# A change to a kernel

A Trainium2 kernel in raw Bass. Each change is traced through the code before it is run; then its result is given, and at the end why.

## The inputs

From the reference program:

~~~python
kernel_name = 'mk_gnn_preln_d2_gnn_r32_e559c8'
~~~

The reference program's inputs, by name, type and shape:

~~~text
x: float32 [512, 1024]
src: int32 [8192]
dst: int32 [8192]
edge_weight: float32 [8192]
L0_gnn_W_hh: float32 [2048, 1024]
L0_gnn_b_hh: float32 [1024]
L0_gnn_W_oo: float32 [2048, 1024]
L0_gnn_b_oo: float32 [1024]
L0_gnn_W_ho: float32 [2048, 1024]
L0_gnn_b_ho: float32 [1024]
L0_gnn_W_a: float32 [1024, 1]
L0_gnn_b_a: float32 [1]
L0_gnn_W_hn: float32 [2048, 1024]
L0_gnn_b_hn: float32 [1024]
L0_gnn_W_on: float32 [2048, 1024]
L0_gnn_b_on: float32 [1024]
L1_gnn_W: float32 [1024, 1024]
L1_gnn_b: float32 [1024]
~~~

## The kernel

This version passes the check below. Parts that the changes do not touch are left out, as marked.

~~~python
from contextlib import ExitStack
import concourse.bass as bass
from concourse import mybir
from concourse.alu_op_type import AluOpType as ALU
# ... lines 5 to 15 stand in the diff
    first = 16
# ... lines 17 to 23 left out
        self.eng, self.sem, self.n = eng, sem, 0
# ... lines 25 to 28 left out
def build(nc, x, src, dst, edge_w, W_hh, b_hh, W_oo, b_oo, W_ho, b_ho, W_a, b_a, W_hn, b_hn, W_on, b_on,
          W_1, b_1, out):
    N, D = x.shape
    E = src.shape[0]
    B, K, T = N // P, D // P, E // P
    H = D // 2
    CT = 8
    NC = T // CT
    CE = CT * P
    RUNS = tile_order(T)
    TE = T - TILE_HH
    kind_of = lambda i: 0 if i < T - TILE_OO else 1
    kinds = [(W_ho, b_ho), (W_oo, b_oo)]
    UNITS = 2 * len(kinds)
    C_TOP = K * UNITS
    C_HH = C_TOP + 2 * K
    C_BOT = C_HH + 2 * K
    C_L1 = C_BOT + 2 * K
    C_END = C_L1 + K
    def chunk_rows(c):
        if c < C_TOP:
            u, k = c // K, c % K
            w, row = kinds[u // 2][0], (u % 2) * D + k * P
        elif C_HH <= c < C_BOT:
            w, row = W_hh, (c - C_HH) * P
        elif c < C_L1:
            bottom = c >= C_BOT
            q, k = (c - (C_BOT if bottom else C_TOP)) // K, c % K
            w, row = (W_hn if bool(q) != bottom else W_on), bottom * D + k * P
        else:
            w, row = W_1, (c - C_L1) * P
# ... lines 60 to 66 stand in the diff
                n *= d
            at = place[0] if over is None else over
            t = nc.alloc_sbuf_tensor_at(name, shape, dt, offset=at)
            if over is None:
                place[0] += (n + 31) // 32 * 32
                assert place[0] <= nc.sbuf_usable_end, (name, place[0])
            return t, at
        def sem(name):
# ... lines 75 to 84 stand in the diff
        pair_size = 2 * (3 + 1) * N * 2
# ... lines 86 to 108 stand in the diff
        pair_row, _ = sb("pair_row", [1, 3, T // 2], F32, over=at)
        nibble, _ = sb("nibble", [1, T // 8, 4], F32, over=at + 3 * T // 2 * 4)
        ident, _ = sb("ident", [P, P], F32)
        node_no, _ = sb("node_no", [P, N], F16)
        zeros, _ = sb("zeros", [P, P], BF16)
        ids_f, _ = sb("ids_f", [P, 3, T], F32)
        ids_i, _ = sb("ids_i", [P, 2, T], I32)
        node_id, _ = sb("node_id", [P, B], F32)
        w_part, _ = sb("w_part", [P, 3, T], F32)
        pair_end, _ = sb("pair_end", [P, T], BF16)
        tile_lo, _ = sb("tile_lo", [T, 2], F32)
        pair_word, _ = sb("pair_word", [1, T // 8], I32)
        w_col, at = sb("w_col", [P, T, 4], BF16)
        part16, _ = sb("part16", [P, T], BF16)
        rest, _ = sb("rest", [P, T], F32, over=at)
        at_w = at
        logit, at = sb("logit", [P, T], F32)
        ex, _ = sb("ex", [P, T], F32, over=at)
        lb, _ = sb("lb", [P, T], F32)
        lifted, _ = sb("lifted", [P, 2, 32], F32)
        liftT, _ = sb("liftT", [P, 2, 32], F32)
        me, _ = sb("me", [P, T], F32, over=at_w + T * 4)
        ba_rep, _ = sb("ba_rep", [P, 1], F32)
        ones_f, _ = sb("ones_f", [P, 1], F32)
        nhalf, _ = sb("nhalf", [P, B], F32)
        stats, _ = sb("stats", [P, B, 2, 6], F32)
# ... lines 135 to 141 stand in the diff
        wsum, _ = sb("wsum", [P, B], F32)
        w_out, _ = sb("w_out", [P, B], F32)
        f_dst, _ = sb("f_dst", [P, B], F32)
        f_src, _ = sb("f_src", [P, B], F32)
        rden, _ = sb("rden", [P, B], F32)
        mx, _ = sb("mx", [P, B], F32)
        mrest, _ = sb("mrest", [P, B], F32)
        mpart, _ = sb("mpart", [P, B, 3], BF16)
        table = [[nc.dram_tensor(f"table{k}{s}", [N, D], F32, kind="Internal").ap() for s in range(2)]
# ... lines 151 to 163 stand in the diff
        consts = sem("consts"); own = sem("dve_step"); consts2 = sem("pool_consts_own")
        idsf_ready = sem("idsf_ready"); idsT_ready = sem("idsT_ready"); ids_ready = sem("ids_ready")
# ... lines 166 to 172 stand in the diff
        wsum_ready = sem("wsum_ready"); wdeg_ready = sem("wdeg_ready"); fac_ready = sem("fac_ready")
        mpart_ready = sem("mpart_ready"); me_done = sem("me_done"); arg_ready = sem("arg_ready"); ex_ready = sem("ex_ready")
        adjT_hi_done = sem("adjT_hi_done"); adjT_lo_done = sem("adjT_lo_done")
# ... lines 176 to 182 stand in the diff
        def bank_ready(eng, unit, j):
# ... lines 184 to 189 left out
            elif unit == TOP:
                if j in (1, 7):
                    eng.wait_ge(chunk_used, first + (2 * K if j == 1 else K))
                else:
                    eng.wait_ge(bank_done, before + (j - 1 if j > 1 else 6))
            elif j == (3 if unit == HH else 7):
# ... lines 196 to 210 stand in the diff
        block = ctx.enter_context(nc.Block())
        AB = ((0, 0), (0, 1), (1, 0))
        fT, wS, hn, adjT = (fT_hi, fT_lo), (w_hi, w_lo), (hn_hi, hn_lo), (adjT_hi, adjT_lo)
        @block.sync
        def _(sp):
            for b in range(B):
                sp.dma_start(xf[:, b, :], x[b * P:(b + 1) * P, :]).then_inc(x_in[b], 16)
            for a, arr in enumerate((src, dst, edge_w)):
                tgt = ids_row[:, a, :] if a < 2 else ids_rowf[:, a, :]
# ... lines 220 to 240 stand in the diff
                    e = 8 * u + j
# ... lines 242 to 278 stand in the diff
            pool.iota(node_no[:, :], [[1, N]], base=0, channel_multiplier=0,
# ... lines 280 to 289 left out
            def power(n, dst_t, src_t, ready, done):
                pool.wait_ge(ready, n)
# ... lines 292 to 338 stand in the diff
                pool.wait_ge(adj_done, T // 2 + pair - (RING - 1))
# ... lines 340 to 345 left out
        def _(act):
            def dst_rep_load(c):
                i0 = c * CT
                for p0, t0, n in RUNS:
# ... lines 350 to 360 stand in the diff
                act.activation(xf[:, b, :], xf[:, b, :], ACT.Relu).then_inc(h_ready, 1)
            hi(1)
            for f in range(K):
# ... lines 364 to 415 stand in the diff
                if first_pair + pair >= RING:
# ... lines 417 to 423 left out
                part = pick_src[slot][:, tiles[0]:2, :]
# ... lines 425 to 437 left out
            for pair in range(EARLY, T // 2):
                pick(pair, (1,), T // 2)
                if pair % CT == CT - 1:
                    act.wait_ge(h_back, 16)
                    b = pair // CT
                    act.activation(hn_hi[:, b, :], hf[:, b, :], ACT.Copy).then_inc(hn_hi_done, 1)
# ... lines 444 to 479 stand in the diff
            def norm_stats(blocks, arrived=None):
                for b in blocks:
                    if arrived is not None:
                        dve.wait_ge(arrived[b], 16)
                    for n in range(2):
                        ins = dve.bn_stats(stats[:, b, n, :], xf[:, b, n * H:(n + 1) * H])
# ... lines 486 to 500 stand in the diff
                                  ALU.mult).then_inc(h_pre, 1)
# ... lines 502 to 532 left out
            for f in range(K):
                dve.wait_ge(fT_hi_done, f + 1)
                dve.tensor_tensor(fT_lo[:, f, :], bank[f][:, :], fT_hi[:, f, :].bitcast(F32), ALU.subtract
# ... lines 536 to 543 stand in the diff
                dve.wait_ge(edge_done, min(z, TE))
                if c == NC - 1:
                    dve.wait_ge(hh_logits, TILE_HH)
                step(dve.tensor_scalar(lb[:, a:z], logit[:, a:z], ba_rep[:, 0:1], None, ALU.add))
                step(dve.tensor_scalar(lifted[:, c % 2, 0:CT], lb[:, a:z], BIG, None, ALU.add))
                if c >= 2:
                    dve.wait_ge(lift_out, 16 * 4 * (c - 1))
                dve.transpose(liftT[:, c % 2, :], lifted[:, c % 2, :]).then_inc(lift_ready, 1)
            def chunk_max(c):
                dve.wait_ge(lift_in, 16 * (c + 1))
# ... lines 554 to 560 stand in the diff
                dve.wait_ge(bias_in[kind % 2], 16 * (kind // 2 + 1))
# ... lines 562 to 600 stand in the diff
                    bank_ready(dve, TOP, j)
                    dve.tensor_tensor(xf[:, m, n * H:(n + 1) * H], bank[j][:, :],
                                      bias[:, 0 if m < BLOCK_H else 1, n * H:(n + 1) * H], ALU.add).then_inc(evac, 1)
            def low_of_edges(side):
                for g in range(K // 2):
                    dve.wait_ge(hh_hi_done, side * (K // 2) + g + 1)
# ... lines 607 to 640 stand in the diff
                if first_pair + pair >= RING:
                    dve.wait_ge(adj_done, first_pair + pair - (RING - 1))
                lo_b, hi_b = dve.snap((word >> (4 * k)) & 3), dve.snap((word >> (4 * k + 2)) & 3)
                with dve.Fori(lo_b, hi_b + 1) as b:
                    for r in range(2):
                        t = pair * 2 + r
                        dve.scalar_tensor_tensor(pick_dst[slot][:, r, :, bass.ds(b * P, P)],
                                                 node_no[:, None, bass.ds(b * P, P)].broadcast_to([P, 3, P]),
                                                 ids_f[:, 1, t:t + 1], parts[:, :, t:t + 1].broadcast_to([P, 3, P]),
# ... lines 650 to 665 stand in the diff
# ... lines 666 to 675 left out
            for b in range(B):
# ... lines 677 to 683 stand in the diff
            step(dve.tensor_scalar(deg_out[:, :], sums[:, :, 0], 1.0, None, ALU.max))
            step(dve.tensor_reduce(mrest[:, :], sums[:, :, 1:4], AX.X, ALU.add))
            step(dve.tensor_scalar(mrest[:, :], mrest[:, :], TINY, None, ALU.max))
            dve.tensor_tensor(w_out[:, :], mrest[:, :], deg_out[:, :], ALU.mult).then_inc(wdeg_ready, 1)
            dve.wait_ge(fac_ready, 1)
            for b in range(B):
# ... lines 690 to 696 stand in the diff
# ... lines 697 to 709 left out
            for b in range(B):
                dve.tensor_scalar(adj[:, b, :], bank[b][:, :], rden[:, b:b + 1], None, ALU.mult).then_inc(adj_ready, 1)
            def low_of(dst_t, s, psum, hi_t, hi_sem, hi_n, done):
                dve.wait_ge(hi_sem, hi_n)
# ... lines 714 to 728 stand in the diff
                for n in range(2):
                    j, a, z = 2 * m + n, n * H, (n + 1) * H
# ... lines 731 to 743 left out
            def second_h_lo(m):
                dve.wait_ge(hn_hi_done, B + m + 1)
                dve.scalar_tensor_tensor(hn_lo[:, m, :], hf[:, m, :], 0.0, hn_hi[:, m, :].bitcast(F32), ALU.max,
# ... lines 747 to 754 stand in the diff
                root(m)
# ... lines 756 to 776 stand in the diff
# ... lines 777 to 815 left out
            for k in range(K):
                chunk(C_TOP + k, k, k % 4, range(2, 8), 8 * UNITS - 8)
            for k in range(K):
# ... lines 819 to 825 stand in the diff
                    else:
                        pe.wait_ge(hh_lo_done, g + 1)
                    for i in range(2):
# ... lines 829 to 835 stand in the diff
            for k in range(2 * K):
                if k == K - 2:
                    transpose_edges(1)
                side = k // K
# ... lines 840 to 896 left out
# ... lines 897 to 903 stand in the diff
# ... lines 904 to 968 left out
~~~

## The check

Each version is built for the chip and then run in the instruction-level simulator with its race detector on. The run must end, and the outputs must be finite and agree with the reference within bounds. A version can fail by a data race, a semaphore race, a deadlock, NaN or inf, wrong values, a read of memory that it has not written, or a refusal by the build. The simulator fills memory that was never written with NaN and refuses most reads of bytes that still belong to an earlier tile.

## Change 1, to the kernel above

~~~diff
--- before.py
+++ after.py
@@ -5,11 +5,13 @@
 ACT = mybir.ActivationFunctionType
 AX = mybir.AxisListType
 F32, F32R, BF16, F16 = mybir.dt.float32, mybir.dt.float32r, mybir.dt.bfloat16, mybir.dt.float16
-F8, I32 = mybir.dt.float8e4, mybir.dt.int32
+F8, U8, I32 = mybir.dt.float8e4, mybir.dt.uint8, mybir.dt.int32
 P = 128
 EPS = 1e-5
 TINY = 1e-30
 BIG = float(2 ** 20)
+MARK = 64.0
+MARK_F8 = 2.0
 TILE_HH, TILE_OO = 2, 12
 BLOCK_H = 1
 def tile_order(T):
@@ -60,7 +62,7 @@
         return w[row:row + P, :]
     with ExitStack() as ctx:
         place = [(nc.sbuf_base + 31) // 32 * 32]
-        size = {F32: 4, F32R: 4, I32: 4, BF16: 2, F16: 2, F8: 1}
+        size = {F32: 4, F32R: 4, I32: 4, BF16: 2, F16: 2, U8: 1}
         def sb(name, shape, dt, over=None):
             n = size[dt]
             for d in shape[1:]:
@@ -75,10 +77,14 @@
             return ctx.enter_context(nc.semaphore(name))
         banks = ctx.enter_context(nc.psum_tensor("banks", [P, 8 * H], F32))
         bank = [banks[:, i * H:(i + 1) * H] for i in range(8)]
-        xf, _ = sb("xf", [P, B, D], F32)
+        xf, at = sb("xf", [P, B, D], F32)
+        STAGE = 8
+        stage, _ = sb("stage", [P, STAGE, H], F32, over=at)
         fT_hi, _ = sb("fT_hi", [P, K, N], F32R)
         fT_lo, _ = sb("fT_lo", [P, K, N], F32R)
-        w_raw, _ = sb("w_raw", [P, 2, D], F32)
+        SLOTS = 4
+        w_raw, at = sb("w_raw", [P, SLOTS, D], F32)
+        out_stage, _ = sb("out_stage", [P, 8, H], F32, over=at)
         w_hi, at = sb("w_hi", [P, 4, D], F32R)
         w_lo, _ = sb("w_lo", [P, 4, D], F32R)
         RING = 4
@@ -86,23 +92,23 @@
         pick_dst = [sb(f"pick_dst{r}", [P, 2, 3, N], BF16, over=at + r * pair_size)[0] for r in range(RING)]
         pick_src = [sb(f"pick_src{r}", [P, 2, N], BF16, over=at + r * pair_size + 2 * 3 * N * 2)[0]
                     for r in range(RING)]
-        member, at = sb("member", [P, B, E], BF16)
+        member, at = sb("member", [P, B, E], U8)
         hn_hi, _ = sb("hn_hi", [P, B, D], F32R, over=at)
         hn_lo, _ = sb("hn_lo", [P, B, D], F32R, over=at + B * D * 4)
         hf, _ = sb("hf", [P, B, D], F32, over=at + 2 * B * D * 4)
         adjwT, _ = sb("adjwT", [P, B, N], F32, over=at + 3 * B * D * 4)
-        ROWS = 6
-        rows, at = sb("rows", [P, ROWS, D], F32)
-        dst_rep, _ = sb("dst_rep", [P, ROWS, CE], I32, over=at)
-        adjT_hi, _ = sb("adjT_hi", [P, B, N], F32R, over=at)
-        adjT_lo, _ = sb("adjT_lo", [P, B, N], F32R, over=at + B * N * 4)
-        stage, at = sb("stage", [P, 4, H], F32)
-        h_edge, _ = sb("h_edge", [P, TILE_HH, D], F32, over=at)
+        ROWS, REPS = 5, 6
+        rows, at = sb("rows", [P, ROWS, 2, D], F32)
+        dst_rep, _ = sb("dst_rep", [P, REPS, CE], I32, over=at)
+        adjT_hi, _ = sb("adjT_hi", [P, B, N], F32R, over=at + ROWS * 2 * D * 4 - 2 * B * N * 4)
+        adjT_lo, _ = sb("adjT_lo", [P, B, N], F32R, over=at + ROWS * 2 * D * 4 - B * N * 4)
+        h_edge, at = sb("h_edge", [P, 2, TILE_HH, D], F32)
         adj, _ = sb("adj", [P, B, N], F32, over=at)
         wa_rep, _ = sb("wa_rep", [P, D], F32)
         bias, at = sb("bias", [P, 2, D], F32)
         masked, _ = sb("masked", [P, CE], BF16, over=at + D * 4)
         lift, at = sb("lift", [P, CE], F32)
+        tally, _ = sb("tally", [P, E // 2], U8, over=at)
         ids_row, _ = sb("ids_row", [T, 2, P], I32, over=at)
         ids_rowf, _ = sb("ids_rowf", [T, 3, P], F32, over=at + 2 * P * 4)
         e_part, at = sb("e_part", [P, 3, T], F32)
@@ -135,7 +141,7 @@
         mv, _ = sb("mv", [P, B, 2], F32)
         veps, _ = sb("veps", [P, B], F32)
         rstd, _ = sb("rstd", [P, B], F32)
-        count, _ = sb("count", [P, B, NC], F32)
+        count, _ = sb("count", [P, B, 2], F32)
         cmax, _ = sb("cmax", [P, B, NC], F32)
         deg_in, _ = sb("deg_in", [P, B], F32)
         deg_out, _ = sb("deg_out", [P, B], F32)
@@ -151,13 +157,13 @@
                  for k in range(3)]
         h_row = nc.dram_tensor("h_row", [N, D], F32, kind="Internal").ap()
         lift_row = nc.dram_tensor("lift_row", [NC, CT, P], F32, kind="Internal").ap()
-        h_out = sem("h_out"); hh_in = [sem(f"hh_in{r}") for r in range(TILE_HH)]; hhT_ready = sem("hhT_ready"); hh_hi_done = sem("hh_hi_done"); hh_lo_done = sem("hh_lo_done"); hh_logits = sem("hh_logits"); h_back = sem("h_back")
+        h_out = sem("h_out"); hh_in = [[sem(f"hh_in{side}{r}") for r in range(TILE_HH)] for side in range(2)]; hhT_ready = sem("hhT_ready"); hh_hi_done = sem("hh_hi_done"); hh_lo_done = sem("hh_lo_done"); hh_logits = sem("hh_logits"); h_back = sem("h_back")
         words_ready = sem("words_ready"); x_in = [sem(f"x_in{b}") for b in range(B)]
         ids_in = sem("ids_in"); wa_in = sem("wa_in")
-        dst_in = [sem(f"dst_in{s}") for s in range(ROWS)]
+        dst_in = [sem(f"dst_in{s}") for s in range(REPS)]
         bias_in = [sem(f"bias_in{s}") for s in range(2)]
-        w_in = [sem(f"w_in{s}") for s in range(2)]
-        stored = [sem(f"stored{s}") for s in range(4)]
+        w_in = [sem(f"w_in{s}") for s in range(SLOTS)]
+        stored = [sem(f"stored{s}") for s in range(STAGE)]
         row_in = [sem(f"row_in{s}") for s in range(ROWS)]
         hi_done = sem("hi_done"); lo_done = sem("lo_done"); chunk_used = sem("chunk_used")
         bank_done = sem("bank_done"); evac = sem("evac")
@@ -166,7 +172,7 @@
         var_ready = sem("var_ready"); rstd_ready = sem("rstd_ready")
         h_pre = sem("h_pre"); h_ready = sem("h_ready"); hT_ready = sem("hT_ready")
         fT_hi_done = sem("fT_hi_done"); fT_lo_done = sem("fT_lo_done")
-        member_done = sem("member_done"); edge_done = sem("edge_done")
+        member_done = sem("member_done"); count_done = sem("count_done"); edge_done = sem("edge_done")
         lift_ready = sem("lift_ready"); lift_out = sem("lift_out"); lift_in = sem("lift_in"); max_done = sem("max_done")
         pair_ready = sem("pair_ready"); odd_ready = sem("odd_ready"); even_ready = sem("even_ready"); own_act = sem("act_step"); adj_done = sem("adj_done"); adj_full = sem("adj_full")
         adj_ready = sem("adj_ready"); adjT_done = sem("adjT_done"); adjwT_ready = sem("adjwT_ready")
@@ -176,7 +182,7 @@
         hn_hi_done = sem("hn_hi_done"); hn_lo_done = sem("hn_lo_done")
         z_done = sem("z_done"); x_again = sem("x_again")
         x2_step = sem("x2_step"); t_ready = sem("t_ready"); out_ready = sem("out_ready")
-        out_stored = [sem(f"out_stored{s}") for s in range(4)]
+        out_stored = sem("out_stored")
         TOP, HH, BOT, L1 = UNITS, UNITS + 1, UNITS + 2, UNITS + 3
         first_chunk = {TOP: C_TOP, HH: C_HH, BOT: C_BOT, L1: C_L1}
         done_before = {TOP: 7 * UNITS, HH: 7 * UNITS + 6, BOT: 7 * UNITS + 9, L1: 7 * UNITS + 15}
@@ -196,15 +202,32 @@
                 eng.wait_ge(chunk_used, first + (2 * K if unit == HH else K))
             else:
                 eng.wait_ge(bank_done, before + j + 1)
-        MIX = 34
+        MIX = 48
+        EDGES_BY = [0] * C_BOT
+        for c in range(20, C_BOT):
+            if c < 28:
+                n = 2 * (c - 19)
+            elif c < 36:
+                n = 16 + min(2 * (c - 27), 13 + (c - 34))
+            elif c < C_HH:
+                n = 30 + min(c - 35, 10)
+            else:
+                n = min(40 + (c - C_HH + 1) // 2, MIX)
+            EDGES_BY[c] = n
+        LIFT_AFTER = (24, 28, 33, 38, 46, C_HH + 15)
+        SEND_AFTER = (26, 30, 34, 40, 47, C_HH + 15)
+        FETCH_AFTER = (27, 31, 36, 42, C_HH, C_HH + 15)
+        MAX_AFTER = (29, 34, 38, 45, C_HH + 8)
         def pairs_after(i):
-            return range(i, i + 1) if i < TE - MIX - 1 else range(i, T // 2)
+            return range(2 * i, 2 * i + 2) if i < TE - MIX - 1 else range(2 * i, T // 2)
+        SP_LIFT = 6
         def send_lift(eng, c):
             eng.wait_ge(lift_ready, c + 1)
             for a in range(0, P, 32):
                 eng.dma_start(lift_row[c, :, a:a + 32], liftT[a:a + CT, c % 2, :]).then_inc(lift_out, 16)
         def fetch_lift(eng, c):
             eng.wait_ge(lift_out, 16 * 4 * (c + 1))
+            eng.wait_ge(count_done, 2 * B)
             if c >= 1:
                 eng.wait_ge(max_done, B * c)
             eng.dma_start(lift[:, :], lift_row[c].rearrange("t p -> (t p)").partition_broadcast(P)).then_inc(lift_in, 16)
@@ -220,21 +243,21 @@
                 for i0, t0, n in RUNS:
                     sp.dma_start(tgt[i0:i0 + n], arr[t0 * P:(t0 + n) * P].rearrange("(t p) -> t p", p=P)).then_inc(ids_in, 16)
             def load(c):
-                if c >= 2:
-                    sp.wait_ge(lo_done, c - 1)
-                sp.dma_start(w_raw[:, c % 2, :], chunk_rows(c)).then_inc(w_in[c % 2], 16)
+                if c >= SLOTS:
+                    sp.wait_ge(lo_done, c - SLOTS + 1)
+                sp.dma_start(w_raw[:, c % SLOTS, :], chunk_rows(c)).then_inc(w_in[c % SLOTS], 16)
             def load_bias(n, vec):
                 sp.dma_start(bias[:, n % 2, :], vec.partition_broadcast(P)).then_inc(bias_in[n % 2], 16)
-            load(0)
-            load(1)
+            LEAD = 7
+            for c in range(SLOTS):
+                load(c)
             sp.dma_start(wa_rep[:, :], W_a.rearrange("d o -> (d o)").partition_broadcast(P)).then_inc(wa_in, 16)
             sp.dma_start(ba_rep[:, :], b_a.partition_broadcast(P)).then_inc(wa_in, 16)
             load_bias(0, b_ho)
             load_bias(1, b_oo)
-            for c in range(2, K + 6):
-                if c == K:
-                    sp.wait_ge(h_ready, B)
-                    sp.dma_start(h_row.rearrange("(b p) d -> p b d", p=P), xf[:, :, :]).then_inc(h_out, 16)
+            sp.wait_ge(h_ready, B)
+            sp.dma_start(h_row.rearrange("(b p) d -> p b d", p=P), xf[:, :, :]).then_inc(h_out, 16)
+            for c in range(SLOTS, K + LEAD):
                 load(c)
             for u in range(UNITS):
                 for j in range(8):
@@ -242,37 +265,35 @@
                     sp.wait_ge(evac, e + 1)
                     m, n = j // 2, j % 2
                     sp.dma_start(table[u // 2][u % 2][m * P:(m + 1) * P, n * H:(n + 1) * H],
-                                 stage[:, e % 4, :]).then_inc(stored[e % 4], 16)
+                                 stage[:, e % STAGE, :]).then_inc(stored[e % STAGE], 16)
                 if u % 2 == 1:
                     load_bias(2 + u // 2, (b_hn, b_on)[u // 2])
-                for c in range(K * (u + 1) + 6, K * (u + 2) + 6):
+                for c in range(K * (u + 1) + LEAD, K * (u + 2) + LEAD):
                     load(c)
-            for c in range(C_TOP + 6 + K, C_HH + 6):
+            for c in range(C_TOP + LEAD + K, C_HH + LEAD):
                 load(c)
             sp.wait_ge(evac, 8 * UNITS + 8)
             load_bias(4, b_hh)
-            for c in range(C_HH + 6, C_BOT + 2):
+            for c in range(C_HH + LEAD, C_BOT + SLOTS):
                 load(c)
-            fetch_lift(sp, 3)
-            for c in range(4, NC):
+            for c in range(SP_LIFT, NC):
                 send_lift(sp, c)
                 fetch_lift(sp, c)
             sp.wait_ge(me_done, 1)
             load_bias(5, b_1)
             sp.dma_start(hf[:, :, :], h_row.rearrange("(b p) d -> p b d", p=P)).then_inc(h_back, 16)
             sp.wait_ge(hn_lo_done, B)
-            for c in range(C_BOT + 2, C_BOT + 6):
+            for c in range(C_BOT + SLOTS, C_BOT + K):
                 load(c)
             for b in range(B):
                 sp.dma_start(hf[:, b, :], x[b * P:(b + 1) * P, :]).then_inc(x_again, 16)
-            for c in range(C_BOT + 6, C_END):
+            for c in range(C_BOT + K, C_END):
                 load(c)
             for j in range(8):
                 m, n = j // 2, j % 2
                 sp.wait_ge(out_ready, j + 1)
-                sp.dma_start(out[m * P:(m + 1) * P, n * H:(n + 1) * H], stage[:, j % 4, :]).then_inc(out_stored[j % 4], 16)
-            for s in range(4):
-                sp.wait_ge(out_stored[s], 32)
+                sp.dma_start(out[m * P:(m + 1) * P, n * H:(n + 1) * H], out_stage[:, j, :]).then_inc(out_stored, 16)
+            sp.wait_ge(out_stored, 16 * 8)
         @block.gpsimd
         def _(pool):
             pool.memset(ident[:, :], 0.0).then_inc(consts2, 1)
@@ -292,47 +313,29 @@
                 pool.tensor_tensor(dst_t[:, :], src_t[:, :], nhalf[:, :], ALU.pow).then_inc(done, 1)
             power(1, rstd, veps, var_ready, rstd_ready)
             pool.wait_ge(ids_ready, 1)
-            def fetch_src(i, kind, s, lap):
-                pool.indirect_dma_start(out=rows[:, s, :], out_offset=None, in_=table[kind][0],
-                                        in_offset=bass.IndirectOffsetOnAxis(ap=ids_i[:, 0, i:i + 1], axis=0)
-                                        ).then_inc(row_in[s], 16)
-            def add_dst(i, kind, s, lap):
-                pool.wait_ge(row_in[s], lap * 32 + 16)
-                pool.indirect_dma_start(out=rows[:, s, :], out_offset=None, in_=table[kind][1],
-                                        in_offset=bass.IndirectOffsetOnAxis(ap=ids_i[:, 1, i:i + 1], axis=0),
-                                        compute_op=ALU.add).then_inc(row_in[s], 16)
+            def fetch(i):
+                kind, slot = kind_of(i), i % ROWS
+                if i >= ROWS:
+                    pool.wait_ge(edge_done, i - ROWS + 1)
+                for side in range(2):
+                    pool.indirect_dma_start(out=rows[:, slot, side, :], out_offset=None, in_=table[kind][side],
+                                            in_offset=bass.IndirectOffsetOnAxis(ap=ids_i[:, side, i:i + 1], axis=0)
+                                            ).then_inc(row_in[slot], 16)
             def tables_stored(kind):
-                for s in range(4):
-                    pool.wait_ge(stored[s], 16 * 4 * (kind + 1))
-            tables_stored(0)
-            AHEAD = 3
-            def step(i):
-                j = i + AHEAD
-                if j < TE:
-                    if kind_of(j) != kind_of(j - 1):
-                        tables_stored(kind_of(j))
-                    if j >= ROWS:
-                        pool.wait_ge(edge_done, j - ROWS + 1)
-                    fetch_src(j, kind_of(j), j % ROWS, j // ROWS)
-                add_dst(i, kind_of(i), i % ROWS, i // ROWS)
-            for i in range(AHEAD):
-                fetch_src(i, 0, i, 0)
-            def fetch_h(side):
+                for s in range(STAGE):
+                    pool.wait_ge(stored[s], 16 * 2 * (kind + 1))
+            pool.wait_ge(h_out, 16)
+            for side in range(2):
                 for r in range(TILE_HH):
                     i = TE + r
-                    pool.indirect_dma_start(out=h_edge[:, r, :], out_offset=None, in_=h_row,
+                    pool.indirect_dma_start(out=h_edge[:, side, r, :], out_offset=None, in_=h_row,
                                             in_offset=bass.IndirectOffsetOnAxis(ap=ids_i[:, side, i:i + 1], axis=0)
-                                            ).then_inc(hh_in[r], 16)
+                                            ).then_inc(hh_in[side][r], 16)
+            tables_stored(0)
             for i in range(TE):
-                if i == 22:
-                    for s in range(4):
-                        pool.wait_ge(stored[s], 2 * 16 * UNITS)
-                    pool.wait_ge(h_out, 16)
-                    fetch_h(0)
-                if i == 29:
-                    pool.wait_ge(hhT_ready, K // 2)
-                    fetch_h(1)
-                step(i)
+                if i and kind_of(i) != kind_of(i - 1):
+                    tables_stored(kind_of(i))
+                fetch(i)
             power(1, f_dst, wsum, wsum_ready, fac_ready)
             power(1, f_src, w_out, wdeg_ready, fac_ready)
             for pair in range(T // 2):
@@ -350,11 +353,13 @@
                     a, z = max(i0, p0), min(i0 + CT, p0 + n)
                     if a < z:
                         t = t0 + a - p0
-                        act.dma_start(dst_rep[:, c % ROWS, (a - i0) * P:(z - i0) * P],
-                                      dst[t * P:(t + z - a) * P].partition_broadcast(P)).then_inc(dst_in[c % ROWS], 16)
+                        act.dma_start(dst_rep[:, c % REPS, (a - i0) * P:(z - i0) * P],
+                                      dst[t * P:(t + z - a) * P].partition_broadcast(P)).then_inc(dst_in[c % REPS], 16)
             def hi(c):
-                act.wait_ge(w_in[c % 2], 16 * (c // 2 + 1))
-                act.activation(w_hi[:, c, :], w_raw[:, c % 2, :], ACT.Copy).then_inc(hi_done, 1)
+                act.wait_ge(w_in[c % SLOTS], 16 * (c // SLOTS + 1))
+                if c >= 4:
+                    act.wait_ge(chunk_used, c - 3)
+                act.activation(w_hi[:, c % 4, :], w_raw[:, c % SLOTS, :], ACT.Copy).then_inc(hi_done, 1)
             hi(0)
             for b in range(B):
                 act.wait_ge(h_pre, b + 1)
@@ -364,52 +369,52 @@
                 act.wait_ge(hT_ready, f + 1)
                 act.activation(fT_hi[:, f, :], bank[f][:, :], ACT.Copy).then_inc(fT_hi_done, 1)
             hi(2)
-            for c in range(ROWS):
+            for c in range(REPS):
                 dst_rep_load(c)
             hi(3)
-            def hi_quad(c0, lap):
-                for r in range(4):
-                    act.wait_ge(w_in[r % 2], lap * 32 + 16 * (r // 2 + 1))
-                    act.wait_ge(chunk_used, c0 + (r - 3))
-                    act.activation(w_hi[:, r, :], w_raw[:, r % 2, :], ACT.Copy).then_inc(hi_done, 1)
             def evacuate(u):
+                if u == 0:
+                    act.wait_ge(h_out, 16)
                 for j in range(8):
                     e = 8 * u + j
                     bank_ready(act, u, j)
-                    if e >= 4:
-                        act.wait_ge(stored[e % 4], 16 * (e // 4))
-                    act.activation(stage[:, e % 4, :], bank[j][:, :], ACT.Copy).then_inc(evac, 1)
-            for u in range(UNITS):
-                with act.Fori(2 * u + 1, 2 * u + 3) as q:
-                    hi_quad(q * 4, q)
-                if u == 0:
-                    for c in range(ROWS, NC):
-                        act.wait_ge(member_done, c - ROWS + 1)
-                        dst_rep_load(c)
-                if u % 2 == 0:
-                    evacuate(u)
-            send_lift(act, 0)
-            with act.Fori(2 * UNITS + 1, 2 * UNITS + 3) as q:
-                hi_quad(q * 4, q)
-            fetch_lift(act, 0)
-            send_lift(act, 1)
-            hi_quad(C_HH - 4, C_HH // 4 - 1)
+                    if e >= STAGE:
+                        act.wait_ge(stored[e % STAGE], 16 * (e // STAGE))
+                    act.activation(stage[:, e % STAGE, :], bank[j][:, :], ACT.Copy).then_inc(evac, 1)
+            def count_nodes(half, b):
+                act.wait_ge(member_done, (half + 1) * NC // 2)
+                if half or b:
+                    act.wait_ge(count_done, half * B + b)
+                act.activation(tally[:, :], member[:, b, half * (E // 2):(half + 1) * (E // 2)], ACT.Copy,
+                               accum_out=count[:, b, half:half + 1]).then_inc(count_done, 1)
             def high_of_edges(side):
                 for g in range(K // 2):
                     act.wait_ge(hhT_ready, side * (K // 2) + g + 1)
                     act.activation(fT_hi[:, 2 * g:2 * g + 2, side * 2 * P:(side + 1) * 2 * P],
                                    bank[4 + g].rearrange("p (f e) -> p f e", f=2), ACT.Copy).then_inc(hh_hi_done, 1)
-            hi_quad(C_HH, C_HH // 4)
-            act.wait_ge(chunk_used, C_HH)
-            high_of_edges(0)
-            hi_quad(C_HH + 4, C_HH // 4 + 1)
-            high_of_edges(1)
-            fetch_lift(act, 1)
-            send_lift(act, 2)
-            with act.Fori(C_HH // 4 + 2, C_HH // 4 + 4) as q:
-                hi_quad(q * 4, q)
-            fetch_lift(act, 2)
-            send_lift(act, 3)
+            sends = {after: c for c, after in enumerate(SEND_AFTER)}
+            fetches = {after: c for c, after in enumerate(FETCH_AFTER)}
+            for c in range(4, C_BOT):
+                if c == C_HH + 4:
+                    act.wait_ge(chunk_used, C_HH)
+                    high_of_edges(0)
+                if c == C_HH + 8:
+                    high_of_edges(1)
+                hi(c)
+                if c == 11:
+                    for r in range(REPS, NC):
+                        act.wait_ge(member_done, r - REPS + 1)
+                        dst_rep_load(r)
+                if c in (11, 27):
+                    evacuate((c - 11) // K)
+                if c in (15, 16, 17, 18):
+                    count_nodes(0, c - 15)
+                if c in (20, 21, 22, 23):
+                    count_nodes(1, c - 20)
+                if c in sends:
+                    send_lift(act, sends[c])
+                if c in fetches:
+                    fetch_lift(act, fetches[c])
             mine = [0]
             def pick(pair, tiles, first_pair):
                 slot = pair % RING
@@ -444,36 +449,39 @@
             for s in range(B):
                 act.wait_ge(adjT_done, B + s + 1)
                 act.activation(adjT_hi[:, s, :], bank[4 + s][:, :], ACT.Copy).then_inc(adjT_hi_done, 1)
-            hi_quad(C_BOT, C_BOT // 4)
+            for c in range(C_BOT, C_BOT + 4):
+                hi(c)
             for f in range(K):
                 act.wait_ge(z_done, f + 1)
                 act.activation(fT_hi[:, f, :], bank[f][:, :], ACT.Copy).then_inc(fT_hi_done, 1)
             act.wait_ge(adjwT_ready, B)
             for s in range(B):
                 act.activation(adjT_hi[:, s, :], adjwT[:, s, :], ACT.Copy).then_inc(adjT_hi_done, 1)
-            with act.Fori(C_BOT // 4 + 1, C_L1 // 4) as q:
-                hi_quad(q * 4, q)
+            for c in range(C_BOT + 4, C_L1):
+                hi(c)
             for b in range(B):
                 act.wait_ge(h_pre, B + b + 1)
                 act.activation(hn_hi[:, b, :], hf[:, b, :], ACT.Relu).then_inc(hn_hi_done, 1)
-            hi_quad(C_L1, C_L1 // 4)
+            for c in range(C_L1, C_L1 + 4):
+                hi(c)
             for f in range(K):
                 act.wait_ge(z_done, K + f + 1)
                 act.activation(fT_hi[:, f, :], bank[f][:, :], ACT.Copy).then_inc(fT_hi_done, 1)
-            hi_quad(C_L1 + 4, C_L1 // 4 + 1)
+            for c in range(C_L1 + 4, C_END):
+                hi(c)
         @block.vector
         def _(dve):
             step = Step(dve, own)
             def build_member(c, b):
                 if b == 0:
-                    dve.wait_ge(dst_in[c % ROWS], 16 * dst_loads(c))
-                ins = dve.tensor_scalar(member[:, b, c * CE:(c + 1) * CE], dst_rep[:, c % ROWS, :],
-                                        node_id[:, b:b + 1], 0.0, ALU.is_equal, ALU.add, accum_out=count[:, b, c:c + 1])
+                    dve.wait_ge(dst_in[c % REPS], 16 * dst_loads(c))
+                ins = dve.tensor_scalar(member[:, b, c * CE:(c + 1) * CE], dst_rep[:, c % REPS, :],
+                                        node_id[:, b:b + 1], MARK, ALU.is_equal, ALU.mult)
                 if b == B - 1:
                     ins.then_inc(member_done, 1)
             def dst_loads(c):
                 total = 0
-                for cc in range(c % ROWS, c + 1, ROWS):
+                for cc in range(c % REPS, c + 1, REPS):
                     for p0, t0, n in RUNS:
                         total += max(cc * CT, p0) < min(cc * CT + CT, p0 + n)
                 return total
@@ -486,15 +494,15 @@
                     step(ins)
                     ins = dve.bn_aggr(mv[:, b, :], stats[:, b, :, :])
                     step(ins)
-            def lo(c0, r, pe_free):
-                dve.wait_ge(hi_done, c0 + (r + 1))
-                if pe_free:
-                    dve.wait_ge(chunk_used, c0 + (r - 3))
-                dve.tensor_tensor(w_lo[:, r, :], w_raw[:, r % 2, :], w_hi[:, r, :].bitcast(F32), ALU.subtract
+            def lo(c):
+                dve.wait_ge(hi_done, c + 1)
+                if c >= 4:
+                    dve.wait_ge(chunk_used, c - 3)
+                dve.tensor_tensor(w_lo[:, c % 4, :], w_raw[:, c % SLOTS, :], w_hi[:, c % 4, :].bitcast(F32), ALU.subtract
                                   ).then_inc(lo_done, 1)
             norm_stats(range(B), x_in)
             dve.tensor_scalar(veps[:, :], mv[:, :, 1], EPS, None, ALU.add).then_inc(var_ready, 1)
-            lo(0, 0, False)
+            lo(0)
             dve.wait_ge(rstd_ready, 1)
             for b in range(B):
                 dve.tensor_scalar(xf[:, b, :], xf[:, b, :], mv[:, b, 0:1], rstd[:, b:b + 1], ALU.subtract,
@@ -536,8 +544,9 @@
                                   ).then_inc(fT_lo_done, 1)
             def edge(i):
                 r = i % ROWS
-                dve.wait_ge(row_in[r], i // ROWS * 32 + 32)
-                dve.scalar_tensor_tensor(rows[:, r, :], rows[:, r, :], 0.0, wa_rep[:, :], ALU.max, ALU.mult,
+                dve.wait_ge(row_in[r], (i // ROWS + 1) * 32)
+                step(dve.tensor_tensor(rows[:, r, 0, :], rows[:, r, 0, :], rows[:, r, 1, :], ALU.add))
+                dve.scalar_tensor_tensor(rows[:, r, 0, :], rows[:, r, 0, :], 0.0, wa_rep[:, :], ALU.max, ALU.mult,
                                          accum_out=logit[:, i:i + 1]).then_inc(edge_done, 1)
             def lift_chunk(c):
                 a, z = c * CT, (c + 1) * CT
@@ -554,7 +563,7 @@
                 for b in range(B):
                     if c or b:
                         dve.wait_ge(max_done, B * c + b)
-                    dve.tensor_tensor_reduce(masked[:, :], lift[:, :], member[:, b, c * CE:(c + 1) * CE], 1.0, 0.0,
+                    dve.tensor_tensor_reduce(masked[:, :], lift[:, :], member[:, b, c * CE:(c + 1) * CE], 1.0 / MARK, 0.0,
                                              ALU.mult, ALU.max, cmax[:, b, c:c + 1]).then_inc(max_done, 1)
             def evacuate(u):
                 kind = u // 2
@@ -562,39 +571,18 @@
                 for j in range(8):
                     e = 8 * u + j
                     bank_ready(dve, u, j)
-                    dve.wait_ge(stored[e % 4], 16 * (e // 4))
+                    dve.wait_ge(stored[e % STAGE], 16 * (e // STAGE))
                     n = j % 2
-                    dve.tensor_tensor(stage[:, e % 4, :], bank[j][:, :], bias[:, kind % 2, n * H:(n + 1) * H],
+                    dve.tensor_tensor(stage[:, e % STAGE, :], bank[j][:, :], bias[:, kind % 2, n * H:(n + 1) * H],
                                       ALU.add).then_inc(evac, 1)
-            for r in range(1, 4):
-                lo(0, r, False)
+            for c in range(1, 4):
+                lo(c)
             split3(w_part, ids_f[:, 2, :], T)
             dve.memset(w_col[:, :, 0:1], 1.0)
             step(dve.tensor_copy(w_col[:, :, 1:4], w_part.rearrange("p k t -> p t k")))
             step(dve.memset(lifted[:, :, :], 0.0))
             dve.wait_ge(words_ready, 1)
             dve.wait_ge(wa_in, 32)
-            for u in range(UNITS + 1):
-                if u < 2:
-                    for c in range(8 * u + 4, 8 * u + 12):
-                        lo(c // 4 * 4, c % 4, True)
-                        for part in (2 * (c - 4), 2 * (c - 4) + 1):
-                            build_member(part // B, part % B)
-                else:
-                    for c in range(8 * u + 4, 8 * u + 12):
-                        lo(c // 4 * 4, c % 4, True)
-                        edge(c - 8 * u - 4 + 8 * (u - 2))
-                if u < UNITS and u % 2 == 1:
-                    evacuate(u)
-                if u == 1:
-                    dve.wait_ge(member_done, NC)
-                    step(dve.tensor_reduce(deg_in[:, :], count[:, :, :], AX.X, ALU.add))
-                if u >= 2:
-                    lift_chunk(u - 2)
-            at_edge = 8 * (UNITS - 1)
-            dve.wait_ge(bias_in[1], 32)
-            dve.wait_ge(bias_in[0], 32)
-            dve.wait_ge(h_out, 16)
             def keep_top(banks):
                 for j in banks:
                     m, n = j // 2, j % 2
@@ -607,34 +595,46 @@
                     part = (slice(None), slice(2 * g, 2 * g + 2), slice(side * 2 * P, (side + 1) * 2 * P))
                     dve.tensor_tensor(fT_lo[part], bank[4 + g].rearrange("p (f e) -> p f e", f=2),
                                       fT_hi[part].bitcast(F32), ALU.subtract).then_inc(hh_lo_done, 1)
-            def lo_and_edges(c0, i):
-                for r in range(4):
-                    lo(c0, r, True)
-                    if r % 2 == 1:
-                        edge(i + r // 2)
-            keep_top(range(2, 8))
-            lo_and_edges(C_HH - 4, at_edge)
-            for r in range(4):
-                lo(C_HH, r, True)
-            keep_top(range(2))
-            low_of_edges(0)
-            chunk_max(0)
-            edge(at_edge + 2)
-            edge(at_edge + 3)
-            lo_and_edges(C_HH + 4, at_edge + 4)
-            low_of_edges(1)
-            lo_and_edges(C_HH + 8, at_edge + 6)
-            lift_chunk(3)
-            chunk_max(1)
-            lo_and_edges(C_HH + 12, at_edge + 8)
+            lifts = {after: c for c, after in enumerate(LIFT_AFTER)}
+            maxes = {after: c for c, after in enumerate(MAX_AFTER)}
+            done = 0
+            for c in range(4, C_BOT):
+                lo(c)
+                if c < 20:
+                    for part in (2 * (c - 4), 2 * (c - 4) + 1):
+                        build_member(part // B, part % B)
+                for i in range(done, EDGES_BY[c]):
+                    edge(i)
+                done = max(done, EDGES_BY[c])
+                if c == 19:
+                    evacuate(1)
+                if c == 35:
+                    evacuate(3)
+                    dve.wait_ge(count_done, 2 * B)
+                    step(dve.tensor_reduce(deg_in[:, :], count[:, :, :], AX.X, ALU.add))
+                if c == C_TOP + 11:
+                    dve.wait_ge(bias_in[1], 32)
+                    dve.wait_ge(bias_in[0], 32)
+                    for s in range(STAGE):
+                        dve.wait_ge(stored[s], 16 * UNITS)
+                    keep_top(range(2, 8))
+                if c == C_HH + 3:
+                    keep_top(range(2))
+                    low_of_edges(0)
+                if c == C_HH + 7:
+                    low_of_edges(1)
+                if c in lifts:
+                    lift_chunk(lifts[c])
+                if c in maxes:
+                    chunk_max(maxes[c])
             dve.wait_ge(bias_in[0], 48)
             for r in range(TILE_HH):
                 for n in range(2):
                     bank_ready(dve, HH, 2 * r + n)
-                    ins = dve.tensor_tensor(h_edge[:, r, n * H:(n + 1) * H], bank[2 * r + n][:, :],
+                    ins = dve.tensor_tensor(h_edge[:, 0, r, n * H:(n + 1) * H], bank[2 * r + n][:, :],
                                             bias[:, 0, n * H:(n + 1) * H], ALU.add)
                 step(ins)
-                dve.scalar_tensor_tensor(h_edge[:, r, :], h_edge[:, r, :], 0.0, wa_rep[:, :], ALU.max, ALU.mult,
+                dve.scalar_tensor_tensor(h_edge[:, 0, r, :], h_edge[:, 0, r, :], 0.0, wa_rep[:, :], ALU.max, ALU.mult,
                                          accum_out=logit[:, TE + r:TE + r + 1]).then_inc(hh_logits, 1)
             def spread(word, pair, parts, first_pair):
                 k, slot = pair % 4, pair % RING
@@ -650,16 +650,15 @@
                                                  ALU.is_equal, ALU.mult)
                 dve.memset(pair_end[:, first_pair + pair:first_pair + pair + 1], 0.0).then_inc(pair_ready, 1)
             words = [dve.value_load(pair_word[0:1, q:q + 1], min_val=0, max_val=16 ** 4 - 1) for q in range(T // 8)]
+            chunk_max(5)
             for t in range(MIX, TE):
                 edge(t)
                 if t % CT == CT - 1 or t == TE - 1:
                     lift_chunk(t // CT)
                 for pair in pairs_after(t - MIX):
                     spread(words[pair // 4], pair, w_part, 0)
-                if t in (MIX + 1, MIX + 4):
-                    chunk_max(2 + (t - MIX) // 4)
-                elif t > MIX + 4 and t % CT == 3:
-                    chunk_max((t - CT) // CT)
+                if t == TE - 2:
+                    chunk_max(6)
             chunk_max(7)
             dve.wait_ge(max_done, B * NC)
             step(dve.tensor_reduce(mx[:, :], cmax[:, :, :], AX.X, ALU.max))
@@ -677,7 +676,7 @@
                 ins = dve.tensor_reduce(wsum[:, b:b + 1], bank[b][:, :], AX.X, ALU.add)
             step(ins)
             step(dve.tensor_scalar(wsum[:, :], wsum[:, :], TINY, None, ALU.max))
-            step(dve.tensor_scalar(deg_in[:, :], deg_in[:, :], 1.0, None, ALU.max))
+            step(dve.tensor_scalar(deg_in[:, :], deg_in[:, :], 1.0 / MARK, 1.0, ALU.mult, ALU.max))
             step(dve.tensor_tensor(mrest[:, :], wsum[:, :], deg_in[:, :], ALU.mult))
             dve.tensor_copy(wsum[:, :], mrest[:, :]).then_inc(wsum_ready, 1)
             sums = bank[4][:, 0:4 * B].rearrange("p (b k) -> p b k", k=4)
@@ -690,7 +689,7 @@
                 dve.tensor_scalar(adj[:, b, :], bank[b][:, :], f_dst[:, b:b + 1], None, ALU.mult).then_inc(adj_ready, 1)
             dve.wait_ge(me_done, 1)
             step(dve.tensor_reduce(me[:, :], bank[5][:, 0:3 * T].rearrange("p (t k) -> p t k", k=3), AX.X, ALU.add))
-            step(dve.tensor_scalar(rest[:, :], me[:, :], -BIG, None, ALU.add))
+            step(dve.tensor_scalar(rest[:, :], me[:, :], 1.0 / MARK_F8, -BIG, ALU.mult, ALU.add))
             dve.tensor_tensor(me[:, :], rest[:, :], lb[:, :], ALU.subtract).then_inc(arg_ready, 1)
             dve.wait_ge(ex_ready, 1)
             split3(e_part, ex[:, :], T)
@@ -714,15 +713,14 @@
                 dve.tensor_tensor(dst_t[:, s, :], psum, hi_t[:, s, :].bitcast(F32), ALU.subtract).then_inc(done, 1)
             for s in range(B):
                 low_of(adjT_lo, s, bank[4 + s][:, :], adjT_hi, adjT_hi_done, s + 1, adjT_lo_done)
-            for r in range(4):
-                lo(C_BOT, r, True)
+            for c in range(C_BOT, C_BOT + 4):
+                lo(c)
             for f in range(K):
                 low_of(fT_lo, f, bank[f][:, :], fT_hi, fT_hi_done, K + f + 1, fT_lo_done)
             for s in range(B):
                 low_of(adjT_lo, s, adjwT[:, s, :], adjT_hi, adjT_hi_done, B + s + 1, adjT_lo_done)
-            with dve.Fori(C_BOT // 4 + 1, C_L1 // 4 - 1) as q:
-                for r in range(4):
-                    lo(q * 4, r, True)
+            for c in range(C_BOT + 4, C_L1 - 4):
+                lo(c)
             dve.wait_ge(x_again, 16 * B)
             dve.wait_ge(fac_ready, 2)
             def second_x(m):
@@ -747,8 +745,8 @@
                                          ALU.subtract).then_inc(hn_lo_done, 1)
             second_x(0)
             root(0)
-            for r in range(4):
-                lo(C_L1 - 4, r, True)
+            for c in range(C_L1 - 4, C_L1):
+                lo(c)
             second_h(0)
             for m in range(1, B):
                 second_x(m)
@@ -756,21 +754,19 @@
                 second_h_lo(m - 1)
                 second_h(m)
             second_h_lo(B - 1)
-            for r in range(4):
-                lo(C_L1, r, True)
+            for c in range(C_L1, C_L1 + 4):
+                lo(c)
             for f in range(K):
                 low_of(fT_lo, f, bank[f][:, :], fT_hi, fT_hi_done, 2 * K + f + 1, fT_lo_done)
-            for r in range(4):
-                lo(C_L1 + 4, r, True)
+            for c in range(C_L1 + 4, C_END):
+                lo(c)
             dve.wait_ge(bias_in[1], 48)
             for j in range(8):
                 m, n = j // 2, j % 2
                 a, z = n * H, (n + 1) * H
                 bank_ready(dve, L1, j)
-                if j >= 4:
-                    dve.wait_ge(out_stored[j % 4], 16)
-                step(dve.tensor_tensor(stage[:, j % 4, :], bank[j][:, :], bias[:, 1, a:z], ALU.add))
-                dve.scalar_tensor_tensor(stage[:, j % 4, :], stage[:, j % 4, :], 0.0, xf[:, m, a:z], ALU.max,
+                step(dve.tensor_tensor(out_stage[:, j, :], bank[j][:, :], bias[:, 1, a:z], ALU.add))
+                dve.scalar_tensor_tensor(out_stage[:, j, :], out_stage[:, j, :], 0.0, xf[:, m, a:z], ALU.max,
                                          ALU.add).then_inc(out_ready, 1)
         @block.tensor
         def _(pe):
@@ -819,7 +815,7 @@
                 chunk(C_TOP + K + k, k, k % 4, range(2), 8 * UNITS - 8)
             def transpose_edges(side):
                 for r in range(TILE_HH):
-                    pe.wait_ge(hh_in[r], 16 * (side + 1))
+                    pe.wait_ge(hh_in[side][r], 16)
                 for g in range(K // 2):
                     if side == 0:
                         pe.wait_ge(evac, 8 * UNITS + g + 3)
@@ -829,7 +825,7 @@
                         for r in range(TILE_HH):
                             f = 2 * g + i
                             ins = pe.transpose(bank[4 + g][:, (2 * i + r) * P:(2 * i + r + 1) * P],
-                                               h_edge[:, r, f * P:(f + 1) * P], ident[:, :])
+                                               h_edge[:, side, r, f * P:(f + 1) * P], ident[:, :])
                     ins.then_inc(hhT_ready, 1)
             transpose_edges(0)
             pe.wait_ge(evac, 8 * UNITS + 8)
@@ -897,7 +893,7 @@
             pe.wait_ge(mpart_ready, 1)
             for t in range(T):
                 for b in range(B):
-                    ins = pe.matmul(bank[5][:, 3 * t:3 * t + 3], member[:, b, t * P:(t + 1) * P], mpart[:, b, :],
+                    ins = pe.matmul(bank[5][:, 3 * t:3 * t + 3], member[:, b, t * P:(t + 1) * P].bitcast(F8), mpart[:, b, :],
                                     start=(b == 0), stop=(b == B - 1))
             ins.then_inc(me_done, 1)
             pe.wait_ge(arg_ready, 1)
~~~

### Trace

1. The diff, hunk by hunk.
- Constants: U8, MARK = 64.0, MARK_F8 = 2.0; F8 leaves the size table.
- Buffers: `stage` (8 slots) over `xf`, `w_raw` 4 slots, `out_stage` over `w_raw`, `member` U8, `rows` `[P, 5, 2, D]`, `dst_rep` 6 slots over `rows`, adjT at the end of `rows`, `h_edge` two sides, `tally` over `lift`, smaller `count`.
- Semaphores: `hh_in` per side, `w_in` ×4, `stored` ×8, one `out_stored`, new `count_done`.
- Schedule tables: EDGES_BY, LIFT_AFTER, SEND_AFTER, FETCH_AFTER, MAX_AFTER.
- sync: deeper weight lead, earlier `h_row` store, SP lifts from chunk 6.
- gpsimd: two plain gathers per edge tile; `h_edge` gathers first.
- scalar: loops unrolled, `count_nodes`, lifts inside the chunk loop.
- vector: member by multiply, edge adds two rows, one chunk loop with evacuations, lifts and maxima.
- tensor: `hh_in[side]`, member bitcast to F8.

2. Sizes. Banks of 2 KiB give H = 512, D = 1024, K = 8; `bank[f]` copied to `fT_hi[:, f, :]` gives N = 512, B = 4. `chunk_max(7)` as the last gives NC = 8, T = 64, E = 8192, TE = 62. UNITS = 4, C_TOP = 32, C_HH = 48, C_BOT = 64, C_L1 = 80, C_END = 88.
Space per partition: `w_raw` +8 KiB, `member` −32, `rows` +16, old `stage` −8, `h_edge` +16, `count` −96 bytes. Net is −96 bytes, so space closes.

3. Do the overlays past `member` fit? `member` is 32 KiB, filled by `hn_hi` and `hn_lo`. `hf` is `rows` 0–16 KiB, `adjwT` 16–24, `adjT_hi` 24–32, `adjT_lo` 32–40; `rows` is 40 KiB. `hf` is reloaded after `sp.wait_ge(me_done, 1)`, when the edge rows are consumed. Closed.

4. `stage` over `xf`: can stage be written while `xf` is still being stored? `act.wait_ge(h_out, 16)` precedes evacuation 0, and unit 0's banks need the transposes of `xf`. `keep_top` writes `xf` after `stored[s] >= 16 * UNITS` = 64, four stores per slot. Closed.

5. Weights: `load(c)` waits `lo_done >= c-3`, so `lo(c-4)` is complete; that waited `hi_done`, so both readers of the slot are finished. `w_in[c%4]` reaches 16*(c//4+1) with one load in flight per slot. Each `out_stage` slot is written after its own L1 bank, and every L1 bank needs `lo(87)`. Closed.

6. Member: 64.0 as U8 is byte 0x40, which is 2.0 in e4m3, undone by `1.0 / MARK_F8`. The max scales by 1/MARK and the degree likewise. `tally` covers 4096 bytes of `lift`; `fetch_lift` waits `count_done >= 8`. Closed.

7. Does the new order deadlock? Edges: EDGES_BY[23] = 8 before `lift_chunk(0)` at 24; 18 at 28; 28 at 33; 33 at 38; 40 at 46; 48 at 63, each enough for its lift. Fetch 0 on ACT at 27 needs lift 0 and the counts, which ACT finishes at 23. `chunk_max(0)` at 29 precedes fetch 1 at 31; `chunk_max(1)` at 34 precedes fetch 2 at 36. SP's load 38, issued before the unit 3 stores, needs `lo(34)`, which does not depend on evacuation 3. No cycle appears.

8. `chunk_max` moved earlier: what else lives in its output? `masked` is `over=at + D * 4` of `bias`, whose shape is `[P, 2, D]` F32. So `masked`, 1024 BF16 = 2048 bytes, is exactly columns 0–511 of `bias[:, 1, :]`. Who uses that slot, and when?
Slot 1 gets `load_bias(1, b_oo)` early, then b_on by `load_bias(2 + u // 2, ...)` at u = 3. `evacuate(3)` has kind 1 and reads `bias[:, kind % 2, ...]`; `keep_top` reads slot 1 for m ≥ 1.

9. Timing on the vector engine. MAX_AFTER = (29, 34, 38, 45, 56), so `chunk_max(0)` runs at c = 29 and `chunk_max(1)` at 34, while `evacuate(3)` runs at c = 35. Both overwrite b_oo before it is read. The removed code ran `chunk_max(0)` only after `keep_top(range(2))`, the last read of slot 1 in that phase; that protection is gone. Evacuation 3 therefore adds masked lift values, not b_oo, for columns 0–511 (even j).

10. Is there also an unordered pair? For `chunk_max(0)` at 29, the vector engine has waited `bias_in[0]` in `evacuate(1)`, but its first visible wait on `bias_in[1]` is in `evacuate(3)`. The DMA of b_oo into slot 1 and the write of `masked` have no wait on `bias_in[1]` between them.
Issuing later DMAs does not by itself await an earlier one. The Trainium skill's DMA page says two DMAs on one queue are not ordered in completion; only the full semaphore shows that data landed.

11. The second pair. After `evac` reaches 32, SP issues `load_bias(3, b_on)` into slot 1. `chunk_max(2)` at c = 38 writes `masked` there. Its waits are `lift_in >= 48`, whose fetch comes from ACT at 36, and `max_done`. `lo(38)` uses a load issued in the u = 2 pass, before `load_bias(3)`. The wait on `bias_in[1] >= 32` comes only at c = 43. This DMA write and the vector write are unordered, and `keep_top` may read damaged b_on.

12. Remaining places. Pool's `tables_stored(0)` waits 32 on each `stored`, after `evacuate(1)`, which follows the 32 member builds, so `rows` does not overtake `dst_rep`. `row_in` counts both gathers to a full 32 per lap, and slot reuse waits `edge_done`. `h_edge` side 1 has its own bytes and semaphore. `out_stored` is awaited only at its total, 128. These close.

13. Weighing. Operands and space show no refusal, and no cycle was found. The fault is `masked` sharing bytes with bias slot 1 while that slot is still live. Wrong values in the type-1 table are certain if the run reaches its end. The unordered bias DMA against `masked` is met first, at c = 29, and again at c = 38 on every schedule, unless an order other than these visible waits covers it, and the detector looks for exactly this. The forecast is a data race, with wrong values as the second reading.

Verdict before the run: it fails with a data race (chance of passing: 4 in 100).

### Result

The version read memory that it had not written, or went out of bounds.

~~~text
RuntimeError: Attempt to read data for sbuf tensor bias_77 (id: 34) accessed memory that's potentially conflicting with
  - masked_78 (line 71, 
~~~

## Trying a fix

Step 9 found it: `bias_77` is read while `masked_78` holds its bytes, which fits `evacuate(3)` at c = 35 after `chunk_max(0)` at 29; the message is cut after line 71. Maxima must follow the slot's last read, `keep_top(range(2, 8))` at 43, and fetches must follow them.

~~~diff
--- before.py
+++ after.py
@@ -217,6 +217,6 @@
         LIFT_AFTER = (24, 28, 33, 38, 46, C_HH + 15)
         SEND_AFTER = (26, 30, 34, 40, 47, C_HH + 15)
-        FETCH_AFTER = (27, 31, 36, 42, C_HH, C_HH + 15)
-        MAX_AFTER = (29, 34, 38, 45, C_HH + 8)
+        FETCH_AFTER = (27, C_HH - 2, C_HH + 2, C_HH + 6, C_HH + 10, C_HH + 15)
+        MAX_AFTER = (C_HH - 4, C_HH, C_HH + 4, C_HH + 8, C_HH + 12)
         def pairs_after(i):
             return range(2 * i, 2 * i + 2) if i < TE - MIX - 1 else range(2 * i, T // 2)
~~~

Maxima at 44, 48, 52, 56 and 60 follow the `bias_in[1]` wait and last slot 1 read at 43; `keep_top(range(2))` reads slot 0. Fetches at 27, 46, 50, 54, 58 and 63 each lie between the maxima they need and serve, so no cycle appears and space is unchanged. The main risk is another fault in this large change, such as the member byte cast or an overlay, which the early stop hid. Chance of passing: 66 in 100.

The patched version failed with a semaphore race.

~~~text
SemaphoreRace: DVE (I-2236) waits for semaphore $164 lift_out >= 128, which can be met by Activation (I-1182) (incremented it to 80), Activation (I-1183) (incremented it to 96), Activation (I-1184) (incremented it to 112), Activation (I-1185) (incremented it to 128) and also by Activation (I-1199) (incremented it to 144), Activation (I-1200) (incremented it to 160), Activation (I-1201) (incremented it to 176), Activation (I-1202) (incremented it to 192): on hardware the wait may pass after either.
~~~

### A second try, on top of the first

The overlay fault no longer shows; the first patch caused this one. A wait of 128 is `16 * 4 * (c - 1)` with c = 3, so it is `lift_chunk(3)` at 38. The counts 80 to 128 are chunk 1's four sends, 144 to 192 those of chunk 2. Before the patch `fetch_lift(act, 1)` at 31 waited for 128 ahead of the send at 34. Moved to 46, it leaves chunk 2's increments ordered after neither the vector engine's wait nor the increments that wait counts, so some could stand in for chunk 1's. The same gap stands before the send of chunk 3 at 40. A send has to follow the complete sends of the chunk before. Putting that wait in `send_lift` covers both engines and every chunk, independently of the fetch schedule.

~~~diff
--- before.py
+++ after.py
@@ -224,4 +224,6 @@
         def send_lift(eng, c):
             eng.wait_ge(lift_ready, c + 1)
+            if c >= 1:
+                eng.wait_ge(lift_out, 16 * 4 * c)
             for a in range(0, P, 32):
                 eng.dma_start(lift_row[c, :, a:a + 32], liftT[a:a + CT, c % 2, :]).then_inc(lift_out, 16)
~~~

Each send now starts only at `lift_out` 64 * c, so later increments follow all those that any earlier lift or fetch wait counts. Chunk 6 on sync waits for 384, which the scalar engine's chunk 5 supplies. The new waits rest only on transfers already issued, so they add no cycle, and they take no space. What remains is the risk of a different fault later in the run, in the member cast, the counts or the overlays. Chance of passing: 76 in 100.

The patched version passed the check.

The pass confirms both hunks together, not on a chip. The patch cures both faults. It gives up the early maxima, now starting at 44 instead of 29. The first cause's "must follow" holds only while `masked` keeps `bias`'s bytes. "A send has to follow the complete sends of the chunk before" is stricter than the rule, since an increment that a wait did not count may also be ordered after that wait. Chunks 1, 5, 6 and 7 were already ordered.

## Why change 1 failed

The deciding rule is the check's: it refuses most reads of bytes that another tile has since taken. Before the change `chunk_max(0)` stood after every `keep_top` call, so b_oo and b_on had been used. That the reading line was `evacuate(3)` is likely: it is the first read of slot 1 after `chunk_max(0)`. By the code alone a chip would be harmed: the vector engine would have overwritten half of b_oo, and the addition would use masked lift values.

The second fault came from the first patch. For a wait for at least a count, an increment it did not count is safe if ordered after the wait or after the counted increments. Fetches on the scalar engine had given that order: the fetch of one chunk waited for its sends before the next chunk's send. Moved later, they left the sends of chunks 2, 3 and 4 without it; the wait inside `send_lift` restores it.

The trace in hindsight. Steps 8 and 9 found the cause; step 13 chose the wrong label. It ranked "The unordered bias DMA against `masked` is met first, at c = 29", and called the stale read "wrong values". The stated check refuses such a read, so the run cannot go on from it to finite wrong values.

Step 11's pair, at c = 38, comes after the likely place of the refused read at 35 and was not reached. Step 13 also placed it "on every schedule", though the refused read, likely at 35, ends the run before it. In the patched version `masked` still lies over `bias`; both pairs are ordered, since every maximum follows the wait `bias_in[1] >= 32` at c = 43.

Step 9 is wrong in one detail: `keep_top(range(2))` has m = 0 and, by `0 if m < BLOCK_H else 1`, reads slot 0. The last read of slot 1 in that phase is `keep_top(range(2, 8))`, which is why maxima can start at 44.

To carry over. When a scratch tile's first write moves earlier, list every later read of the overlaid bytes that comes before they are written again for their own tensor; under this check most such reads are refused as another tile's bytes, before any wrong value appears. When a wait moves later, check which later increments of its semaphore it had kept behind the counted ones.
